# A change to a kernel

A Trainium2 kernel in raw Bass. Each change is traced through the code before it is run; then its result is given, and at the end why.

## The inputs

From the reference program:

~~~python
kernel_name = 'mk_conv_preact_d4_conv_nchw256_r4_29c0bb'
~~~

The reference program's inputs, by name, type and shape:

~~~text
x: float32 [16, 64, 16, 16]
L0_conv_od1_ca: float32 [16, 64]
L0_conv_od1_fs: float32 [64, 16]
L0_conv_od1_fc: float32 [64, 16]
L0_conv_od1_ff: float32 [64, 16]
L0_conv_od1_fw: float32 [64, 16]
L0_conv_od1_sp: float32 [1, 64, 3, 3]
L0_conv_od1_W: float32 [64, 64]
L0_conv_bn1_g: float32 [64]
L0_conv_bn1_b: float32 [64]
L0_conv_bn1_m: float32 [64]
L0_conv_bn1_v: float32 [64]
L0_conv_od2_ca: float32 [16, 64]
L0_conv_od2_fs: float32 [64, 16]
L0_conv_od2_fc: float32 [64, 16]
L0_conv_od2_ff: float32 [128, 16]
L0_conv_od2_fw: float32 [128, 16]
L0_conv_od2_sp: float32 [1, 64, 3, 3]
L0_conv_od2_W: float32 [128, 64]
L0_conv_bn2_g: float32 [128]
L0_conv_bn2_b: float32 [128]
L0_conv_bn2_m: float32 [128]
L0_conv_bn2_v: float32 [128]
L0_conv_proj_w: float32 [64, 128]
L0_conv_bn3_g: float32 [64]
L0_conv_bn3_b: float32 [64]
L0_conv_bn3_m: float32 [64]
L0_conv_bn3_v: float32 [64]
L0_conv_ca_w1: float32 [4, 64]
L0_conv_ca_w2: float32 [64, 4]
L0_conv_sa_w: float32 [1, 2, 7, 7]
L1_conv_Wk: float32 [64, 64]
L1_conv_bk: float32 [64]
L1_conv_Wq: float32 [64, 64]
L1_conv_bq: float32 [64]
L1_conv_Wv: float32 [64, 64]
L1_conv_bv: float32 [64]
L1_conv_Wr: float32 [64, 64]
L1_conv_br: float32 [64]
L1_conv_w_dw: float32 [64, 2]
L2_conv_W3: float32 [64, 64, 3, 3]
L2_conv_W1: float32 [64, 64]
L2_conv_b: float32 [64, 8]
L3_conv_w_qk: float32 [128, 64]
L3_conv_qk_g: float32 [128]
L3_conv_qk_b: float32 [128]
L3_conv_qk_m: float32 [128]
L3_conv_qk_v: float32 [128]
L3_conv_w_v: float32 [64, 64]
L3_conv_v_g: float32 [64]
L3_conv_v_b: float32 [64]
L3_conv_v_m: float32 [64]
L3_conv_v_v: float32 [64]
L3_conv_w_pe: float32 [64, 1, 5, 5]
L3_conv_pe_g: float32 [64]
L3_conv_pe_b: float32 [64]
L3_conv_pe_m: float32 [64]
L3_conv_pe_v: float32 [64]
L3_conv_w_proj: float32 [64, 64]
L3_conv_pr_g: float32 [64]
L3_conv_pr_b: float32 [64]
L3_conv_pr_m: float32 [64]
L3_conv_pr_v: float32 [64]
~~~

## The kernel

This version passes the check below. Parts that the changes do not touch are left out, as marked.

~~~python
from contextlib import ExitStack
import numpy as np
import concourse.bass as bass
from concourse import mybir
P = 128
C = 64
NB = 16
NP = NB // 2
W = 16
HW = W * W
CH = NP // 2
NK = HW // P
HEADS = 8
HD = C // HEADS
AREA = 4
AP_ = HW // AREA
NT = NP * AREA
MASKED = -1e30
# ... lines 19 to 25 stand in the diff
          ("Wk", 128), ("Wq", 128), ("Wv", 128), ("Wr", 128), ("bv_row", 128), ("bq_row", 128), ("w0_row", 128),
          ("w1_row", 128),
# ... lines 28 to 45 stand in the diff
def program(nc, x_in, const_in, shift_in, weight_in, param_in, out):
    F32 = mybir.dt.float32
    BF16 = mybir.dt.bfloat16
# ... lines 49 to 52 left out
    out_dram = out.rearrange("(t b) c h w -> (b c) t (h w)", b=2)
    const_at, const_n = places(CONST)
    weight_at, weight_n = places(WEIGHT)
    param_at, param_n = places(PARAM)
    with ExitStack() as ctx:
        def sb(name, cols, dt=F32):
            return ctx.enter_context(nc.sbuf_tensor(name, [P, cols], dt))[:, :]
        def sem(name):
            return ctx.enter_context(nc.semaphore(name))
        psum = ctx.enter_context(nc.psum_tensor("psum", [P, 8 * 512], F32))
        def bank(n, a=0, b=512):
            return psum[:, n * 512 + a:n * 512 + b]
        X = sb("X", NP * HW).rearrange("p (t n) -> p t n", t=NP)
        const = sb("const", const_n)
        weight = sb("weight", weight_n)
        param = sb("param", param_n)
        shift = sb("shift", NK * 324, BF16).rearrange("p (k y x) -> p k y x", k=NK, y=18)
        def cst(name):
            return const[:, const_at[name][0]:const_at[name][1]]
        def wt(name):
            return weight[:, weight_at[name][0]:weight_at[name][1]]
        def par(name):
            return param[:, param_at[name][0]:param_at[name][1]]
        ident = cst("ident")
        K7 = wt("K7").rearrange("p (k c n) -> p k c n", k=NK, c=2)
        lap = [None, cst("lap1").rearrange("p (k n) -> p k n", k=NK), cst("lap2").rearrange("p (k n) -> p k n", k=NK)]
# ... lines 79 to 85 stand in the diff
            small_bytes[0] += cols
# ... lines 87 to 93 stand in the diff
        gn_d, gn_d2, gn_ve, gn_rs, gn_nb = ([sm(NP) for _ in range(4)] for _ in range(5))
        xmean = sm(NP)
        ctx1, ctx2, gate1, gate2 = sm(NP), sm(NP), sm(4 * NP), sm(6 * NP)
        afw1, sa1, afw2, sa2 = sm(NP), sm(NP), sm(NB), sm(NB)
        hsum1, hsum3 = sm(NP), sm(NP)
        pooled = sm(2 * NP)
        mlp_r, mlp_s, cag = sm(2 * NP), sm(NP), sm(NP)
        sT = sm(2 * NK * NB).rearrange("p (c k i) -> p c k i", c=2, k=NK)
# ... lines 102 to 113 stand in the diff
            used[0] += cols
            assert used[0] <= AREA_COLS, used[0]
            return region[:, used[0] - cols:used[0]]
        FULL = NP * HW
        def pairs(cols=HW):
            return take(NP * cols).rearrange("p (t n) -> p t n", t=NP)
        used[0] = 0
        xn0, xs0, h1, hs1, h3, h4, x_add = (pairs() for _ in range(7))
        h2 = take(NB * HW).rearrange("p (t b n) -> p t b n", t=NP, b=2)
        wd1 = pairs(128)
        wd2 = pairs(128)
        wsps = [pairs(18) for _ in range(2)]
        taps_rest = [take(2 * NP * 18) for _ in range(2)]
        conv48 = [take(HW) for _ in range(2)]
        gate_map = [take(HW) for _ in range(3)]
        taps3 = [sb(f"taps3_{i}", 3 * 2 * NP * 18, BF16) for i in range(2)]
        used[0] = 0
        xn1 = pairs()
        xT = take(FULL).rearrange("p (k t c) -> p k t c", k=NK, t=NP)
        lT = [xT] + [take(FULL).rearrange("p (k t c) -> p k t c", k=NK, t=NP) for _ in range(2)]
        ek = pairs()
        ekT = take(FULL).rearrange("p (k t c) -> p k t c", k=NK, t=NP)
        vT = take(FULL).rearrange("p (t k c) -> p t k c", t=NP, k=NK)
        qT = take(FULL).rearrange("p (t k c) -> p t k c", t=NP, k=NK)
        q1 = xn1
        e_l = [pairs(), pairs(), ek]
        e_lT = [take(FULL).rearrange("p (k t c) -> p k t c", k=NK, t=NP) for _ in range(3)]
        att = take(NP * 384).rearrange("p (t s c) -> p t s c", t=NP, s=3)
        ctxT = pairs(128)
        mix = e_l[0][:, :, 0:128]
        mix2 = e_l[1][:, :, 0:128]
        wr_s = take(128)
# ... lines 146 to 168 stand in the diff
                 "sum2_mm map2_ready map2_mm hs1_ready y2_mm h2_ready y3_mm h3_ready pooled_ready mlp1_mm mlp1_ready "
                 "mlp2_mm cag_ready h4_ready h4T_mm sT_part sT_ready conv7_mm map3_ready map3_mm xadd_ready "
                 "k_mm kmax_ready kbias_ready ek_ready ekT_mm ekT_ready xT_mm xT_ready vT_mm vT_ready qT_mm ql_ready "
                 "qmax_ready qsub_ready qexp_ready qsum_ready qrec_ready qsm_ready q_mm q_ready "
                 "lT_mm lT_ready l_mm lmax_ready lbias_ready el_ready elT_mm elT_ready a_mm amask_ready ctxT_ready "
                 "amax_ready arec_ready att_ready cw_mm mix_step mix_ready y1out_mm rec1 "
                 "het_mm q3_mm q3_ready k3_mm k3_ready km_act km_dve km_pool v3_mm v3_ready twice_ready va_mm va_ready pe_mm acc_start acc_step "
# ... lines 176 to 182 stand in the diff
         sum2_mm, map2_ready, map2_mm, hs1_ready, y2_mm, h2_ready, y3_mm, h3_ready, pooled_ready, mlp1_mm, mlp1_ready,
         mlp2_mm, cag_ready, h4_ready, h4T_mm, sT_part, sT_ready, conv7_mm, map3_ready, map3_mm, xadd_ready,
         k_mm, kmax_ready, kbias_ready, ek_ready, ekT_mm, ekT_ready, xT_mm, xT_ready, vT_mm, vT_ready, qT_mm, ql_ready,
# ... lines 186 to 188 left out
         het_mm, q3_mm, q3_ready, k3_mm, k3_ready, km_act, km_dve, km_pool, v3_mm, v3_ready, twice_ready, va_mm, va_ready, pe_mm, acc_start, acc_step,
         s_mm, smax_ready, ssub_ready, e3_ready, e3T_mm, e3T_ready, o_mm, orec_ready, ob_ready, oT_mm, opp_ready,
         y3out_mm, xt_ready, yout_ready, dve_small, dve_gn) = (S[n] for n in names)
        x_ready = [sem(f"x{l}_ready") for l in range(1, 4)]
        gn_stat, gn_mv, gn_avg, gn_var, gn_pow, gn_coef, xn_ready = (
            sem(n)
            for n in ("gn_stat", "gn_mv", "gn_avg", "gn_var", "gn_pow", "gn_coef", "xn_ready"))
        ring = {"bulk": [0, 1, 2, 3, 4, 5], "small": [6, 7]}
        claimed = {"bulk": 0, "small": 0}
        reader = {}
        where = {}
        def claim(pe, key, sem_of_reader, value, kind="bulk"):
            n = ring[kind][claimed[kind] % len(ring[kind])]
            claimed[kind] += 1
            if n in reader:
                pe.wait_ge(*reader[n])
            reader[n] = (sem_of_reader, value)
            where[key] = n
            return n
        block = ctx.enter_context(nc.Block())
        @block.tensor
        def _(pe):
            mm, tr = nc.tensor.matmul, nc.tensor.transpose
            def group_means(l, g):
                pe.wait_ge(gn_mv, NP * l + 4 * (g + 1))
                n = claim(pe, ("gn", l, g), gn_coef, 2 * l + g + 1, "small")
                mm(bank(n, 0, 8), cst("pairavg"), mv[l][:, 4 * g:4 * g + 4, :].rearrange("p t s -> p (t s)"),
# ... lines 216 to 219 left out
            def gated_conv(i, src, src_ready, ctx_, ctx_src, ca, gates, n_gates, sems):
# ... lines 221 to 223 left out
                mm(bank(n, 0, NP)[0:32, :], wt(ca), ctx_src, start=True, stop=True).then_inc(ctx_mm_, 1)
# ... lines 225 to 242 left out
                for k in range(NK):
                    for tap in range(9):
                        dy, dx = tap // 3, tap % 3
# ... lines 246 to 280 left out
            def y2(t):
                pe.wait_ge(hs1_ready, t // 2 + 1)
                for b in range(2):
                    n = claim(pe, ("y2", t, b), h2_ready, 2 * t + b + 1)
                    half = slice(64 * b, 64 * b + 64)
                    mm(bank(n, 0, HW), wd2[half, t, :], hs1[half, t, :], start=True, stop=True).then_inc(y2_mm, 1)
# ... lines 287 to 298 left out
            pe.wait_ge(pooled_ready, CH + 1)
            n = claim(pe, "mlp1", mlp1_ready, 1, "small")
            mm(bank(n, 0, 2 * NP)[0:8, :], wt("caw1"), pooled, start=True, stop=True).then_inc(mlp1_mm, 1)
            pe.wait_ge(mlp1_ready, 2)
            n = claim(pe, "mlp2", cag_ready, 1, "small")
            mm(bank(n, 0, NP), wt("caw2")[0:8, :], mlp_s[0:8, :], start=True, stop=True).then_inc(mlp2_mm, 1)
# ... lines 305 to 394 left out
            def context_out(t):
                pe.wait_ge(ctxT_ready, t + 1)
                n = claim(pe, ("cw", t), mix_ready, t + 1, "small")
                mm(bank(n, 0, 128), ctxT[:, t, :], wr_s, start=True, stop=True).then_inc(cw_mm, 1)
# ... lines 399 to 406 left out
            def out1(t):
# ... lines 408 to 410 left out
                mm(bank(n, 0, HW), mix2[:, t, :], q1[:, t, :], start=True, stop=True).then_inc(y1out_mm, 1)
            for g in range(2):
                group_means(1, g)
            pe.wait_ge(row_ready, 1)
# ... lines 415 to 436 left out
            pe.wait_ge(hetw_ready, 1)
            for j in range(CH):
                pe.wait_ge(xn_ready, 2 * NP + 2 * j + 2)
                n = claim(pe, ("het", j), x_ready[2], 2 * j + 2)
                for tap in range(9):
                    dy, dx = tap // 3, tap % 3
                    last = mm(bank(n), W3[:, tap, :], xn_pad[:, 2 * j:2 * j + 2, dy:dy + W, dx:dx + W],
# ... lines 444 to 447 left out
            def block3_in(j):
                pe.wait_ge(xn_ready, 3 * NP + 2 * j + 2)
                xj = xn3[:, 2 * j:2 * j + 2, :].rearrange("p t n -> p (t n)")
                for key, w, mm_sem, ready, v in (("q3", "qW", q3_mm, q3_ready, 2 * j + 2),
                                                 ("k3", "kW", k3_mm, k3_ready, j + 1),
                                                 ("v3", "vW", v3_mm, v3_ready, j + 1)):
                    n = claim(pe, (key, j), ready, v)
                    mm(bank(n), wt(w), xj, start=True, stop=True).then_inc(mm_sem, 1)
            def block3_v(j):
                pe.wait_ge(v3_ready, j + 1)
                pe.wait_ge(twice_ready, 4 * (j + 1))
                for t in (2 * j, 2 * j + 1):
                    n = claim(pe, ("va", t), va_ready, 2 * t + 2)
                    for a in range(AREA):
# ... lines 462 to 473 stand in the diff
                    pe.wait_ge(q3_ready, 2 * j + 2)
                    pe.wait_ge(km_act, KM_ACT * (j + 1))
                    pe.wait_ge(km_dve, KM_DVE * (j + 1))
                n = claim(pe, ("s", u), ssub_ready, u + 1)
                mm(bank(n), qb[:, u, :, :].rearrange("p b n -> p (b n)"),
                   km[:, j % 2, u % 8, :, :].rearrange("p h m -> p (h m)"), start=True, stop=True).then_inc(s_mm, 1)
            def probs_T(u):
                pe.wait_ge(e3_ready, u + 1)
                n = claim(pe, ("e3T", u), e3T_ready, u + 1)
                for hp in range(HEADS // 2):
                    last = tr(bank(n, hp * 128, (hp + 1) * 128), e3[:, u % NE, hp * 128:(hp + 1) * 128], ident)
                last.then_inc(e3T_mm, 1)
            def values3(u):
                pe.wait_ge(e3T_ready, u + 1)
# ... lines 488 to 494 stand in the diff
                    last = mm(dst[:, :, 2 * hp:2 * hp + 2, :].rearrange("p b h e -> p b (h e)"),
                              e3T[:, u % NE, hp * 128:(hp + 1) * 128],
# ... lines 497 to 499 left out
            def back3(t):
                pe.wait_ge(ob_ready, 4 * t + 4)
                n = claim(pe, ("oT", t), opp_ready, t + 1)
                for a in range(AREA):
                    last = mm(bank(n, a * AP_, (a + 1) * AP_), ob[:, (4 * t + a) % 8, :, :].rearrange("p b c -> p (b c)"),
                              cst("fold"), start=True, stop=True)
                last.then_inc(oT_mm, 1)
            def out3(t):
                pe.wait_ge(opp_ready, t + 1)
# ... lines 509 to 524 stand in the diff
                    values3(u - 3)
                if u >= 8 and u % 4 == 0:
                    back3(u // 4 - 2)
# ... lines 528 to 530 left out
        def _(dve):
# ... lines 532 to 545 left out
            def gn_variance(l, g):
# ... lines 547 to 550 left out
                c = slice(4 * g, 4 * g + 4)
                step(v.tensor_tensor(gn_d[l][:, c], mv[l][:, c, 0], avg[:, :, 0], ALU.subtract))
                step(v.tensor_tensor(gn_d2[l][:, c], gn_d[l][:, c], gn_d[l][:, c], ALU.mult))
                v.scalar_tensor_tensor(out=gn_ve[l][:, c], in0=gn_d2[l][:, c], scalar=GN_EPS, in1=avg[:, :, 1],
                                       op0=ALU.add, op1=ALU.add).then_inc(gn_var, 1)
            def gn_coefs(l, g):
# ... lines 557 to 560 left out
                v.scalar_tensor_tensor(out=gn_nb[l][:, c], in0=avg[:, :, 0], scalar=-1.0, in1=gn_rs[l][:, c],
                                       op0=ALU.mult, op1=ALU.mult).then_inc(gn_coef, 1)
            def gn_apply(l, t, dst):
                dve.wait_ge(gn_coef, 2 * l + t // 4 + 1)
                src = X[:, t, :]
                if len(dst.shape) == 3:
                    src = src.rearrange("p (y x) -> p y x", y=W)
# ... lines 568 to 570 left out
            v.tensor_scalar(bn_ve, par("v"), 1e-5, None, ALU.add).then_inc(bn_ve_ready, 1)
# ... lines 572 to 577 left out
            for g in range(2):
                gn_coefs(0, g)
                c = slice(4 * g, 4 * g + 4)
                v.tensor_tensor(xmean[:, c], gn_d[0][:, c], gn_rs[0][:, c], ALU.mult).then_inc(xmean_ready, 1)
            for t in range(NP):
                gn_apply(0, t, xn0[:, t, :])
            dve.wait_ge(bn_pow_ready, 1)
            step(v.tensor_tensor(bn_s, par("g"), bn_ve, ALU.mult))
            step(v.tensor_tensor(bn_t, par("m"), bn_s, ALU.mult))
            v.tensor_tensor(bn_t, par("b"), bn_t, ALU.subtract).then_inc(bn_ready, 1)
            dve.wait_ge(bn_ready, 1)
            def gated(i, n_gates, xsrc, xdst, Wname, wsp, wd, sems, scale):
# ... lines 590 to 595 left out
                v.tensor_tensor(wsps[i], wt(wsp).unsqueeze(1).broadcast_to([P, NP, 18]),
                                gate[:, 0:NP].unsqueeze(2).broadcast_to([P, NP, 18]), ALU.mult).then_inc(dyn_ready_, 1)
# ... lines 598 to 616 left out
                for j in range(CH):
                    dve.wait_ge(map_mm_, j + 1)
                    v.tensor_tensor(xdst[:, 2 * j:2 * j + 2, :].rearrange("p t n -> p (t n)"),
                                    xsrc[:, 2 * j:2 * j + 2, :].rearrange("p t n -> p (t n)"),
                                    bank(where[("map", i, j)]), ALU.mult).then_inc(xs_ready_, 1)
# ... lines 622 to 625 left out
            v.tensor_tensor(w0br, par("w0"), par("br"), ALU.mult).then_inc(bias_ready, 1)
            v.tensor_reduce(hb_sum, par("hb"), X_AXIS, ALU.add).then_inc(bias_ready, 1)
            step(v.tensor_tensor(W3, W3, cst("het").unsqueeze(1).broadcast_to([P, 9, 128]), ALU.mult))
            step(v.tensor_scalar(cst("het"), cst("het"), -1.0, 1.0, ALU.mult, ALU.add))
            step(v.tensor_tensor(wt("Wc"), wt("Wc"), cst("het"), ALU.mult))
            v.tensor_tensor(W3[:, 4, :], W3[:, 4, :], wt("Wc"), ALU.add).then_inc(hetw_ready, 1)
# ... lines 632 to 638 left out
            v.tensor_scalar(pooled[:, 0:NP], hsum3, 1.0 / HW, None, ALU.mult).then_inc(pooled_ready, 1)
# ... lines 640 to 643 left out
            v.tensor_tensor(mlp_s[0:8, :], mlp_r[0:8, 0:NP], mlp_r[0:8, NP:2 * NP], ALU.add).then_inc(mlp1_ready, 1)
            dve.wait_ge(cag_ready, 1)
            for t in range(NP):
                v.tensor_scalar(h4[:, t, :], h3[:, t, :], cag[:, t:t + 1], None, ALU.mult).then_inc(h4_ready, 1)
            for j in range(CH):
                dve.wait_ge(h4T_mm, j + 1)
                src = bank(where[("h4T", j)]).rearrange("p (q k b c) -> p q k b c", q=2, k=NK, b=2)
# ... lines 651 to 655 left out
            dve.wait_ge(sT_part, 2 * CH)
            v.tensor_scalar(sT[:, 0, :, :], sT[:, 0, :, :], 1.0 / C, None, ALU.mult).then_inc(sT_ready, 1)
            for j in range(CH):
                dve.wait_ge(map3_mm, j + 1)
                c = slice(2 * j, 2 * j + 2)
                v.tensor_tensor(x_add[:, c, :].rearrange("p t n -> p (t n)"), h4[:, c, :].rearrange("p t n -> p (t n)"),
                                bank(where[("map", 2, j)]), ALU.mult).then_inc(xadd_ready, 1)
                dve.wait_ge(xadd_ready, j + 1)
                v.tensor_tensor(X[:, c, :], X[:, c, :], x_add[:, c, :], ALU.add).then_inc(x_ready[0], 1)
# ... lines 665 to 676 left out
            v.tensor_tensor(wr_s, wt("Wr"), wt("w0_row"), ALU.mult).then_inc(row_ready, 1)
            def keys_max(j):
# ... lines 679 to 681 left out
                step(v.tensor_scalar(kmax[:, c], kmax[:, c], par("bk"), None, ALU.add))
                v.tensor_scalar(kbias[:, c], kmax[:, c], -1.0, par("bk"), ALU.mult, ALU.add).then_inc(kbias_ready, 1)
            def level_max(j, s):
                c = slice(2 * j, 2 * j + 2)
                if s == 0:
                    src = xn1[:, c, :]
                    dve.wait_ge(xn_ready, 1 * NP + 2 * j + 2)
                else:
                    stepn = j * 2 + s - 1
                    dve.wait_ge(l_mm, stepn + 1)
                    src = bank(where[("l", stepn)]).rearrange("p (t n) -> p t n", t=2)
                step(v.tensor_reduce(lmax[s][:, c], src, X_AXIS, ALU.max))
                v.tensor_scalar(lbias[s][:, c], lmax[s][:, c], -1.0, None, ALU.mult).then_inc(lbias_ready, 1)
            def tokens(j):
                c = slice(2 * j, 2 * j + 2)
                for key, mm_sem, dst, row, ready in (("qT", qT_mm, qT, "bq_row", ql_ready), ("vT", vT_mm, vT, "bv_row", vT_ready)):
                    dve.wait_ge(mm_sem, j + 1)
                    v.tensor_tensor(dst[:, c, :, :].rearrange("p t k c -> p (t k) c"),
                                    bank(where[(key, j)]).rearrange("p (t c) -> p t c", t=4),
                                    wt(row).unsqueeze(1).broadcast_to([P, 4, 128]), ALU.add).then_inc(ready, 1)
# ... lines 702 to 716 left out
            def scores_in(t):
                dve.wait_ge(a_mm, t + 1)
                n = where[("a", t)]
                v.tensor_tensor(att[:, t, :, :], bank(n, 0, 384).rearrange("p (s c) -> p s c", s=3),
                                cst("apart").unsqueeze(1).broadcast_to([P, 3, 128]), ALU.add).then_inc(amask_ready, 1)
                v.tensor_tensor(ctxT[:, t, :], bank(n, 384, 512), cst("own"), ALU.mult).then_inc(ctxT_ready, 1)
# ... lines 723 to 726 left out
                v.scalar_tensor_tensor(out=abias[:, t, :], in0=amax[:, t, :], scalar=-1.0, in1=lrec[:, t, :],
                                       op0=ALU.mult, op1=ALU.mult).then_inc(arec_ready, 1)
            def mixing(t):
# ... lines 730 to 738 left out
                v.scalar_tensor_tensor(out=mix2[:, t, :], in0=bank(where[("cw", t)], 0, 128), scalar=krec[:, t:t + 1],
                                       in1=mix[:, t, :], op0=ALU.mult, op1=ALU.add).then_inc(mix_ready, 1)
            def add_out1(t):
                dve.wait_ge(y1out_mm, t + 1)
                v.scalar_tensor_tensor(out=X[:, t, :], in0=bank(where[("y1out", t)], 0, HW), scalar=w0br,
                                       in1=X[:, t, :], op0=ALU.add, op1=ALU.add).then_inc(x_ready[1], 1)
                gn_stats(2, t, x_ready[1], t + 1)
            dve.wait_ge(bias_ready, 2)
# ... lines 747 to 763 left out
            dve.wait_ge(zero_ready, 1)
            next_norm(2, lambda t: xn_pad[:, t, 1:17, 1:17])
            for j in range(CH):
                dve.wait_ge(het_mm, j + 1)
                n = where[("het", j)]
                for q in range(2):
                    t = 2 * j + q
                    v.scalar_tensor_tensor(out=X[:, t, :], in0=bank(n, q * HW, (q + 1) * HW), scalar=hb_sum,
                                           in1=X[:, t, :], op0=ALU.add, op1=ALU.add).then_inc(x_ready[2], 1)
                for t in (2 * j, 2 * j + 1):
                    gn_stats(3, t, x_ready[2], t + 1)
                if j % 2:
                    gn_aggr(3, j // 2)
            next_norm(3, lambda t: xn3[:, t, :])
            def masked_keys(j):
                dve.wait_ge(k3_ready, j + 1)
# ... lines 780 to 786 stand in the diff
                if t == 0:
                    dve.wait_ge(zero3_ready, 6)
                src = bank(where[("va", t)]).rearrange("p (a g h d) -> p a g h d", a=AREA, g=8, h=2)
                for hh in range(2):
# ... lines 791 to 817 stand in the diff
                v.tensor_tensor(s_sub[:, u % NE, :].rearrange("p (h m) -> p h m", h=HEADS), src,
                                smax[:, u, :].unsqueeze(2).broadcast_to([P, HEADS, AP_]), ALU.subtract)\
                    .then_inc(ssub_ready, 1)
            def normalise(w):
# ... lines 822 to 824 left out
                src = bank(where[("o", w)]).rearrange("p (t r) -> p t r", t=2)[:, :, 0:144]\
                    .rearrange("p t (b h e) -> p t b h e", b=2, h=HEADS)
                for b in range(2):
                    half = slice(64 * b, 64 * b + 64)
                    v.reciprocal(orec[half, 2 * w:2 * w + 2, :], src[half, :, b, :, 8]).then_inc(orec_ready, 1)
                for b in range(2):
                    half = slice(64 * b, 64 * b + 64)
                    dve.wait_ge(orec_ready, 2 * w + b + 1)
                    at = (2 * w) % 8
                    v.tensor_tensor(ob[half, at:at + 2, b, :].rearrange("p t (h d) -> p t h d", h=HEADS),
                                    src[half, :, b, :, 0:8],
                                    orec[half, 2 * w:2 * w + 2, :].unsqueeze(3).broadcast_to([64, 2, HEADS, HD]),
# ... lines 837 to 876 stand in the diff
                    add_pos(u // 4 - 2)
                if u >= 8 and u % 4 == 3:
                    add_out3(u // 4 - 2)
        @block.scalar
        def _(act):
            a = nc.scalar
            def gates(i, n_gates, gate, sems, tag):
# ... lines 884 to 889 left out
                a.activation(gate_map[i][0:NB, :], bank(where[("sum", i)], 0, HW)[0:NB, :], ACT.Sigmoid)\
# ... lines 891 to 907 left out
            def silu3(t):
                act.wait_ge(y3_mm, t + 1)
                a.activation(h3[:, t, :], bank(where[("y3", t)], 0, HW), ACT.Silu, scale=bn_s[:, BN3:BN3 + 1],
# ... lines 911 to 919 left out
            a.activation(gate_map[2][0:NB, :], bank(where["conv7"], 0, HW)[0:NB, :], ACT.Sigmoid).then_inc(map3_ready, 1)
# ... lines 921 to 931 left out
            def exp_level(j, s):
# ... lines 933 to 935 left out
                for q in range(2):
                    t = 2 * j + q
                    if s == 0:
                        src = xn1[:, t, :]
                    else:
                        src = bank(where[("l", j * 2 + s - 1)], q * HW, (q + 1) * HW)
# ... lines 942 to 983 left out
            def block3_qkv(j):
                act.wait_ge(q3_mm, j + 1)
                if j == 0:
                    act.wait_ge(zero3_ready, 6)
                src = bank(where[("q3", j)]).rearrange("p (t n) -> p t n", t=8)
                for b in range(2):
                    half = slice(64 * b, 64 * b + 64)
# ... lines 991 to 997 stand in the diff
                             bank(where[("v3", j)]).rearrange("p (t y x) -> p t y x", t=2, y=W), ACT.Identity,
                             scale=bn_s[:, BNV:BNV + 1], bias=bn_t[:, BNV:BNV + 1]).then_inc(v3_ready, 1)
                act.wait_ge(k3_ready, j + 1)
# ... lines 1001 to 1007 stand in the diff
                if u >= NE:
                    act.wait_ge(e3T_mm, u - NE + 1)
                a.activation(e3[:, u % NE, :], s_sub[:, u % NE, :], ACT.Exp, scale=HD ** -0.5).then_inc(e3_ready, 1)
# ... lines 1011 to 1015 left out
            def shifted_input(t):
                act.wait_ge(xn_ready, 3 * NP + t + 1)
                a.activation(X[:, t, :], X[:, t, :], ACT.Identity, bias=bn_t[:, BNPR:BNPR + 1]).then_inc(xt_ready, 1)
            block3_qkv(0)
# ... lines 1020 to 1026 stand in the diff
                if u >= 2:
                    probs_out(u - 2)
        @block.gpsimd
        def _(pool):
            g_ = nc.gpsimd
            g_.memset(half_neg, -0.5).then_inc(half_ready, 1)
            def gn_power(l):
                for g in range(2):
                    pool.wait_ge(gn_var, 2 * l + g + 1)
                    c = slice(4 * g, 4 * g + 4)
                    g_.tensor_tensor(gn_rs[l][:, c], gn_ve[l][:, c], half_neg[:, 0:4], ALU.pow).then_inc(gn_pow, 1)
            pool.wait_ge(half_ready, 1)
            gn_power(0)
            pool.wait_ge(bn_ve_ready, 1)
            g_.tensor_tensor(bn_ve, bn_ve, half_neg, ALU.pow).then_inc(bn_pow_ready, 1)
            g_.memset(xn_pad.rearrange("p t y x -> p (t y x)"), 0.0).then_inc(zero_ready, 1)
            g_.memset(v_pad.rearrange("p t y x -> p (t y x)"), 0.0).then_inc(zero3_ready, 1)
# ... lines 1044 to 1051 stand in the diff
            g_.memset(qb.rearrange("p t b n -> p (t b n)"), 0.0).then_inc(zero3_ready, 1)
            g_.memset(va.rearrange("p t b h e -> p (t b h e)"), 0.0).then_inc(zero3_ready, 1)
            g_.memset(ob.rearrange("p t b c -> p (t b c)"), 0.0).then_inc(zero3_ready, 1)
            for hh in range(2):
                pool.wait_ge(zero3_ready, 4 + hh)
                half = slice(64 * hh, 64 * hh + 64)
                ones = va[half, :, :, :, :].rearrange("p t b (g h) e -> p (t b g) h e", h=2)
                g_.memset(ones[:, :, hh, 8], 1.0).then_inc(zero3_ready, 1)
            pool.wait_ge(zero3_ready, 6)
            gn_power(3)
            for j in range(CH):
                pool.wait_ge(v3_ready, j + 1)
                if j:
                    pool.wait_ge(va_mm, 2 * j)
                for t in (2 * j, 2 * j + 1):
                    at = 4 * (t % 2)
                    for r in range(2):
                        g_.tensor_copy(v_twice[:, at:at + 4, r, :].rearrange("p t (y x) -> p t y x", y=4),
                                       v_pad[:, t, 2:18, 2:18].rearrange("p (t y) x -> p t y x", t=4))\
                            .then_inc(twice_ready, 1)
        @block.sync
        def _(sp):
            for j in range(CH):
                sp.dma_start(X[:, 2 * j:2 * j + 2, :], x_dram[:, 2 * j:2 * j + 2, :]).then_inc(x_loaded[j], 16)
                if j == 0:
                    sp.dma_start(param, param_in).then_inc(param_loaded, 16)
            sp.dma_start(const, const_in).then_inc(const_loaded, 16)
            cut = weight_at["K7"][0]
# ... lines 1080 to 1089 stand in the diff
    out[:k, :m] = w
    out[k:, m:] = w
    return out
def pack(table, parts):
    at, n = places(table)
    out = np.zeros((P, n), np.float32)
    for name, (a, b) in at.items():
        w = np.asarray(parts[name])
# ... lines 1098 to 1100 left out
def constants():
    i = np.arange(P)
    same_group = (i[:, None] // 2 == i[None] // 2) * 0.5
    own = (i[:, None] // C == i[None] // C) * 1.0
    y, x = np.divmod(np.arange(HW), W)
    def blur(ksize, sigma):
        a = np.arange(ksize, dtype=np.float64) - (ksize - 1) / 2.0
        g = np.exp(-a ** 2 / (2.0 * sigma ** 2))
        g = g / g.sum()
        k2 = (g[:, None] * g[None, :]).astype(np.float32).astype(np.float64)
        r = ksize // 2
        dy, dx = y[:, None] - y[None] + r, x[:, None] - x[None] + r
        inside = (dy >= 0) & (dy < ksize) & (dx >= 0) & (dx < ksize)
        return np.where(inside, k2[np.clip(dy, 0, ksize - 1), np.clip(dx, 0, ksize - 1)], 0.0)
    b1 = blur(3, 1.6)
    b2 = b1 @ blur(5, 1.6 * 2.0 ** (1.0 / 3.0))
    def chunks(m):
        return m.reshape(NK, P, -1).transpose(1, 0, 2).reshape(P, -1)
    het = ((i[:, None] % C) // (C // 8) - i[None] % C) % 2 == 0
    spread = np.zeros((NB, NP, P))
    for t in range(NP):
        for b in range(2):
            spread[2 * t + b, t, b * C:(b + 1) * C] = 1.0
    const = pack(CONST, {
# ... lines 1125 to 1131 stand in the diff
def layout(i):
    def col(a):
        return np.tile(np.asarray(a).reshape(-1, 1), (P // np.asarray(a).size, 1))
    def row(a):
        return np.broadcast_to(np.tile(np.asarray(a), 2), (P, P))
    o1, o2 = "L0_conv_od1_", "L0_conv_od2_"
    gates2 = [two(i[o2 + k].T) for k in ("fs", "fc")]
    for k in ("ff", "fw"):
        for b in range(2):
            g = np.zeros((32, P), np.float32)
            g[16 * b:16 * b + 16] = i[o2 + k].T
            gates2.append(g)
    y, x = np.divmod(np.arange(HW), W)
    ky, kx = y[:, None] - y[None] + 3, x[:, None] - x[None] + 3
    beyond = (ky < 0) | (ky > 6) | (kx < 0) | (kx > 6)
    k7 = i["L0_conv_sa_w"][0][:, np.clip(ky, 0, 6), np.clip(kx, 0, 6)].copy()
    k7[:, beyond] = 0.0
    k7 = k7.reshape(2, NK, P, HW).transpose(2, 1, 0, 3).reshape(P, -1)
    w3 = i["L2_conv_W3"]
    weight = pack(WEIGHT, {
        "ca1": two(i[o1 + "ca"].T), "gates1": np.concatenate([two(i[o1 + k].T) for k in ("fs", "fc", "ff", "fw")], 1),
        "sp1": two(i[o1 + "sp"][0].reshape(C, 9)), "W1": two(i[o1 + "W"].T),
        "ca2": two(i[o2 + "ca"].T), "gates2": np.concatenate(gates2, 1),
        "sp2": two(i[o2 + "sp"][0].reshape(C, 9)), "W2": np.tile(i[o2 + "W"].T, (2, 1)),
# ... lines 1156 to 1159 left out
        "W3": np.concatenate([two(w3[:, :, t // 3, t % 3].T) for t in range(9)], 1), "Wc": two(i["L2_conv_W1"].T),
        "qW": two(i["L3_conv_w_qk"][:C].T), "kW": two(i["L3_conv_w_qk"][C:].T), "vW": two(i["L3_conv_w_v"].T),
        "pW": two(i["L3_conv_w_proj"].T)})
# ... lines 1163 to 1173 stand in the diff
    from concourse.bass_utils import run_bass_kernel_spmd
    i = {k: np.asarray(a) for k, a in inputs.items()}
    const, shift = constants()
    weight, param = layout(i)
    arrays = {"x": np.ascontiguousarray(i["x"]), "const_in": const, "shift_in": shift, "weight_in": weight,
# ... lines 1179 to 1182 left out
    out = nc.dram_tensor("out", (NB, C, W, W), mybir.dt.float32, kind="ExternalOutput").ap()
# ... lines 1184 to 1186 left out
~~~

## The check

Each version is built for the chip and then run in the instruction-level simulator with its race detector on. The run must end, and the outputs must be finite and agree with the reference within bounds. A version can fail by a data race, a semaphore race, a deadlock, NaN or inf, wrong values, a read of memory that it has not written, or a refusal by the build. The simulator fills memory that was never written with NaN and refuses most reads of bytes that still belong to an earlier tile.

## Change 1, to the kernel above

~~~diff
--- before.py
+++ after.py
@@ -19,7 +19,7 @@
 BF16_ONE = 0x3F80
 GN_EPS = 1e-5
 CONST = [("ident", 128), ("pairavg", 128), ("own", 128), ("apart", 128), ("fold", 64), ("lap1", 2 * HW),
-         ("lap2", 2 * HW), ("headmask", HEADS), ("het", 128), ("spread", NP * 128), ("sumparts", NB)]
+         ("lap2", 2 * HW), ("headmask", HEADS), ("het", 128), ("spread", NP * 128), ("sumparts", NB), ("eye4", 32)]
 WEIGHT = [("ca1", 32), ("gates1", 4 * 128), ("sp1", 18), ("W1", 128),
           ("ca2", 32), ("gates2", 6 * 128), ("sp2", 18), ("W2", 128), ("proj", 64), ("caw1", 8), ("caw2", 128),
           ("K7", NK * 2 * HW),
@@ -28,18 +28,20 @@
           ("W3", 9 * 128), ("Wc", 128),
           ("qW", 128), ("kW", 128), ("vW", 128), ("pW", 128)]
 BN1, BN2, BN3, BNQ, BNK, BNV, BNPE, BNPR = range(8)
-NBN = 8
-PARAM = [("g", NBN), ("b", NBN), ("m", NBN), ("v", NBN), ("bk", 1), ("br", 1), ("w0", 1), ("hb", 8), ("pe", 25)]
+PE_HALF = 8
+NBN = 10
+PARAM = [("g", NBN), ("b", NBN), ("m", NBN), ("v", NBN), ("bk", 1), ("br", 1), ("w0", 1), ("hb", 8), ("pe", 25), ("pe4", 10)]
 def places(table):
     at, out = 0, {}
     for name, n in table:
         out[name] = (at, at + n)
         at += n
     return out, at
-PE_TAPS = 9
+PE_ROWS = 4
 KM_ACT = 3
 KM_DVE = HEADS - KM_ACT
-TAPS5 = [(dy, dx) for dy in range(5) for dx in range(5)]
+DVE_TAPS = [(dy, dx) for dy in range(PE_ROWS, 5) for dx in range(5)]
+ND = len(DVE_TAPS)
 def level_step(j, s):
     g, jj = divmod(j, 2)
     return 6 * g + (jj if s == 0 else 2 + 2 * jj + s - 1)
@@ -79,7 +81,7 @@
         W3 = wt("W3").rearrange("p (t o) -> p t o", t=9)
         xn_pad = sb("xn_pad", NP * 324).rearrange("p (t y x) -> p t y x", t=NP, y=18)
         v_pad = sb("v_pad", NP * 400).rearrange("p (t y x) -> p t y x", t=NP, y=20)
-        diag = sb("diag", PE_TAPS * 128).rearrange("p (t o) -> p t o", t=PE_TAPS)
+        w4 = sb("w4", 2 * 5 * 32).rearrange("p (h x o) -> p h x o", h=2, x=5)
         small_bytes = [0]
         small = sb("small", 1200)
         def sm(cols):
@@ -87,7 +89,7 @@
             assert small_bytes[0] <= 1200
             return small[:, small_bytes[0] - cols:small_bytes[0]]
         bn_s, bn_t, bn_ve = sm(NBN), sm(NBN), sm(NBN)
-        half_neg = sm(8)
+        half_neg = sm(NBN)
         w0br, hb_sum = sm(1), sm(1)
         stats = [sm(NP * 6).rearrange("p (t s) -> p t s", t=NP) for _ in range(4)]
         mv = [sm(NP * 2).rearrange("p (t s) -> p t s", t=NP) for _ in range(4)]
@@ -102,12 +104,12 @@
         kmax, kbias, ksum, krec = sm(NP), sm(NP), sm(NP), sm(NP)
         lmax, lbias = ([sm(NP) for _ in range(3)] for _ in range(2))
         lsum, lrec = (sm(3 * NP).rearrange("p (t s) -> p t s", t=NP) for _ in range(2))
-        pe_w = sm(25)
+        pe_w, pe4_w = sm(25), sm(10)
         amax, abias, asum, arec = (sm(3 * NP).rearrange("p (t s) -> p t s", t=NP) for _ in range(4))
         qmax, qsum, qrec = (sm(NP * NK * 2) for _ in range(3))
         smax = sb("smax", NT * HEADS).rearrange("p (t h) -> p t h", t=NT)
         orec = sb("orec", NT * HEADS).rearrange("p (t h) -> p t h", t=NT)
-        AREA_COLS = 32300
+        AREA_COLS = 33400
         region = sb("region", AREA_COLS)
         used = [0]
         def take(cols):
@@ -146,23 +148,24 @@
         used[0] = 0
         xn3 = pairs()
         qb = take(NT * 128).rearrange("p (t b n) -> p t b n", t=NT, b=2)
-        k3 = pairs()
+        k3 = take(2 * 512).rearrange("p (s n) -> p s n", s=2)
         km = take(2 * 8 * 512).rearrange("p (s t h m) -> p s t h m", s=2, t=8, h=HEADS)
         va = take(NT * 144).rearrange("p (t b h e) -> p t b h e", t=NT, b=2, h=HEADS, e=9)
         NE = 3
         s_sub = take(NE * 512).rearrange("p (r n) -> p r n", r=NE)
         e3 = take(NE * 512).rearrange("p (r n) -> p r n", r=NE)
         e3T = take(NE * 512).rearrange("p (r n) -> p r n", r=NE)
-        acc = pairs()
         ob = take(8 * 128).rearrange("p (t b c) -> p t b c", t=8, b=2)
-        opp = take(2 * HW).rearrange("p (r n) -> p r n", r=2)
-        yout = pairs()
+        acc, opp, yout = (xn_pad.rearrange("p t y x -> p (t y x)")[:, a * HW:b * HW].rearrange("p (s n) -> p s n", n=HW)
+                          for a, b in ((0, 4), (4, 6), (6, 10)))
+        v4 = take(2 * 4 * 2 * 320).rearrange("p (s c t y x) -> p s c t y x", s=2, c=4, t=2, y=16)
         v_twice = take(8 * 2 * AP_).rearrange("p (t r m) -> p t r m", t=8, r=2)
         x_loaded = [sem(f"x_loaded{j}") for j in range(CH)]
         const_loaded, param_loaded, w_early, w_late, shift_loaded = (
             sem(n) for n in ("const_loaded", "param_loaded", "w_early", "w_late", "shift_loaded"))
-        stored = sem("stored")
-        names = ("half_ready bn_ve_ready bn_pow_ready bias_ready bn_ready row_ready zero_ready zero3_ready diag_ready hetw_ready "
+        stored = [sem(f"stored{r}") for r in range(4)]
+        v4_ready = [sem(f"v4_ready{r}") for r in range(2)]
+        names = ("half_ready bn_ve_ready bn_pow_ready bias_ready bn_ready row_ready zero_ready zero3_ready diag_ready pe4_ready hetw_ready "
                  "xmean_ready ctx1_mm ctx1_ready gate1_mm gate1_ready dyn1_ready taps1_mm split1 split1_ready conv1_mm conv1_ready "
                  "sum1_mm map1_ready map1_mm xs0_ready y1_mm h1_ready "
                  "ctx2_mm ctx2_ready gate2_mm gate2_ready dyn2_ready taps2_mm split2 split2_ready conv2_mm conv2_ready "
@@ -176,7 +179,7 @@
                  "s_mm smax_ready ssub_ready e3_ready e3T_mm e3T_ready o_mm orec_ready ob_ready oT_mm opp_ready "
                  "y3out_mm xt_ready yout_ready dve_small dve_gn").split()
         S = {n: sem(n) for n in names}
-        (half_ready, bn_ve_ready, bn_pow_ready, bias_ready, bn_ready, row_ready, zero_ready, zero3_ready, diag_ready, hetw_ready,
+        (half_ready, bn_ve_ready, bn_pow_ready, bias_ready, bn_ready, row_ready, zero_ready, zero3_ready, diag_ready, pe4_ready, hetw_ready,
          xmean_ready, ctx1_mm, ctx1_ready, gate1_mm, gate1_ready, dyn1_ready, taps1_mm, split1, split1_ready, conv1_mm, conv1_ready,
          sum1_mm, map1_ready, map1_mm, xs0_ready, y1_mm, h1_ready,
          ctx2_mm, ctx2_ready, gate2_mm, gate2_ready, dyn2_ready, taps2_mm, split2, split2_ready, conv2_mm, conv2_ready,
@@ -462,12 +465,15 @@
                         last = tr(bank(n, a * 128, (a + 1) * 128), v_twice[:, (4 * t + a) % 8, :, :].rearrange("p r m -> p (r m)"),
                                   ident)
                     last.then_inc(va_mm, 1)
-                for t in (2 * j, 2 * j + 1):
-                    n = claim(pe, ("pe", t), acc_start, t + 1)
-                    for i, (dy, dx) in enumerate(TAPS5[:PE_TAPS]):
-                        last = mm(bank(n, 0, HW), diag[:, i, :], v_pad[:, t, dy:dy + W, dx:dx + W],
-                                  start=(i == 0), stop=(i == PE_TAPS - 1))
-                    last.then_inc(pe_mm, 1)
+            def block3_pos(j):
+                pe.wait_ge(v4_ready[j % 2], 16 * 16 * (j // 2 + 1))
+                n = claim(pe, ("pe", j), acc_start, 2 * j + 2)
+                for dx in range(5):
+                    for c in range(4):
+                        last = mm(bank(n)[32 * c:32 * c + 32, :], w4[:, c % 2, dx, :],
+                                  v4[:, j % 2, c, :, :, dx:dx + W], start=(dx == 0), stop=(dx == 4),
+                                  tile_position=(0, 32 * c))
+                last.then_inc(pe_mm, 1)
             def scores3(u):
                 j = u // 8
                 if u % 8 == 0:
@@ -488,7 +494,7 @@
                 if u % 4 == 0:
                     pe.wait_ge(va_ready, 2 * (u // 4) + 2)
                 if u % 2 == 0:
-                    claim(pe, ("o", u // 2), ob_ready, 2 * (u // 2) + 2)
+                    claim(pe, ("o", u // 2), ob_ready, 2 * (u // 2) + 2, "small")
                 n = where[("o", u // 2)]
                 dst = bank(n, (u % 2) * 256, (u % 2) * 256 + 144).rearrange("p (b h e) -> p b h e", b=2, h=HEADS)
                 for hp in range(HEADS // 2):
@@ -509,16 +515,19 @@
                 n = claim(pe, ("y3out", t), yout_ready, t + 1)
                 mm(bank(n, 0, HW), wt("pW"), opp[:, t % 2, :], start=True, stop=True).then_inc(y3out_mm, 1)
             block3_in(0)
-            pe.wait_ge(diag_ready, PE_TAPS)
+            pe.wait_ge(diag_ready, 3)
             pe.wait_ge(zero3_ready, 6)
             block3_v(0)
+            block3_pos(0)
             for u in range(NT + 8):
                 if u < NT:
                     scores3(u)
-                if u % 8 == 3 and u // 8 + 1 < CH:
+                if u % 8 == 2 and u // 8 + 1 < CH:
                     block3_in(u // 8 + 1)
-                if u % 8 == 5 and u // 8 + 1 < CH:
+                if u % 8 == 4 and u // 8 + 1 < CH:
                     block3_v(u // 8 + 1)
+                if u % 8 == 6 and u // 8 + 1 < CH:
+                    block3_pos(u // 8 + 1)
                 if 2 <= u < NT + 2:
                     probs_T(u - 2)
                 if 3 <= u < NT + 3:
@@ -780,7 +789,7 @@
                 if j >= 2:
                     dve.wait_ge(s_mm, 8 * (j - 1))
                 for h in range(KM_ACT, HEADS):
-                    v.tensor_scalar(km[:, j % 2, :, h, :], k3[:, 2 * j:2 * j + 2, :].rearrange("p t (a m) -> p (t a) m", a=AREA),
+                    v.tensor_scalar(km[:, j % 2, :, h, :], k3[:, j % 2, :].rearrange("p (t m) -> p t m", t=8),
                                     cst("headmask")[:, h:h + 1], None, ALU.mult).then_inc(km_dve, 1)
             def values_in(t):
                 dve.wait_ge(va_mm, t + 1)
@@ -791,27 +800,29 @@
                     half = slice(64 * hh, 64 * hh + 64)
                     dst = va[half, 4 * t:4 * t + 4, :, :, :].rearrange("p t b (g h) e -> p t (b g) h e", h=2)
                     v.tensor_copy(dst[:, :, :, hh, 0:8], src[half, :, :, hh, :]).then_inc(va_ready, 1)
-            DVE_TAPS = TAPS5[PE_TAPS:]
-            ND = len(DVE_TAPS)
             def tap(t, i):
                 dy, dx = DVE_TAPS[i]
                 win = v_pad[:, t, dy:dy + W, dx:dx + W]
-                a = acc[:, t, :].rearrange("p (y x) -> p y x", y=W)
+                a = acc[:, t % 4, :].rearrange("p (y x) -> p y x", y=W)
                 if i == 0:
-                    dve.wait_ge(pe_mm, t + 1)
-                    prev, done_sem = bank(where[("pe", t)], 0, HW).rearrange("p (y x) -> p y x", y=W), acc_start
+                    dve.wait_ge(pe_mm, t // 2 + 1)
+                    q = t % 2
+                    prev = bank(where[("pe", t // 2)], q * HW, (q + 1) * HW).rearrange("p (y x) -> p y x", y=W)
+                    done_sem = acc_start
                 else:
                     if i == 1:
                         dve.wait_ge(acc_start, t + 1)
                     else:
-                        dve.wait_ge(acc_step, (ND - 1) * t + i - 1)
+                        dve.wait_ge(acc_step, (ND - 1) * 2 * (t // 2) + 2 * (i - 2) + t % 2 + 1)
                     prev, done_sem = a, acc_step
-                v.scalar_tensor_tensor(out=a, in0=win, scalar=pe_w[:, PE_TAPS + i:PE_TAPS + i + 1], in1=prev,
+                v.scalar_tensor_tensor(out=a, in0=win, scalar=pe_w[:, 5 * PE_ROWS + i:5 * PE_ROWS + i + 1], in1=prev,
                                        op0=ALU.mult, op1=ALU.add).then_inc(done_sem, 1)
-            def softmax_in(u):
+            def softmax_max(u):
                 dve.wait_ge(s_mm, u + 1)
                 src = bank(where[("s", u)]).rearrange("p (h m) -> p h m", h=HEADS)
                 v.tensor_reduce(smax[:, u, :], src, X_AXIS, ALU.max).then_inc(smax_ready, 1)
+            def softmax_in(u):
+                src = bank(where[("s", u)]).rearrange("p (h m) -> p h m", h=HEADS)
                 dve.wait_ge(smax_ready, u + 1)
                 if u >= NE:
                     dve.wait_ge(e3_ready, u - NE + 1)
@@ -837,40 +848,45 @@
                                     ALU.mult).then_inc(ob_ready, 1)
             def add_pos(t):
                 dve.wait_ge(oT_mm, t + 1)
-                dve.wait_ge(acc_step, (ND - 1) * (t + 1))
+                dve.wait_ge(acc_step, (ND - 1) * 2 * (t // 2 + 1) - 1 + t % 2)
                 if t >= 2:
                     dve.wait_ge(y3out_mm, t - 1)
                 v.scalar_tensor_tensor(out=opp[:, t % 2, :], in0=bank(where[("oT", t)], 0, HW), scalar=bn_t[:, BNPE:BNPE + 1],
-                                       in1=acc[:, t, :], op0=ALU.add, op1=ALU.add).then_inc(opp_ready, 1)
+                                       in1=acc[:, t % 4, :], op0=ALU.add, op1=ALU.add).then_inc(opp_ready, 1)
             def add_out3(t):
                 dve.wait_ge(y3out_mm, t + 1)
                 dve.wait_ge(xt_ready, t + 1)
-                v.scalar_tensor_tensor(out=yout[:, t, :], in0=bank(where[("y3out", t)], 0, HW),
+                if t >= 4:
+                    dve.wait_ge(stored[t % 4], 16 * (t // 4))
+                v.scalar_tensor_tensor(out=yout[:, t % 4, :], in0=bank(where[("y3out", t)], 0, HW),
                                        scalar=bn_s[:, BNPR:BNPR + 1], in1=X[:, t, :], op0=ALU.mult, op1=ALU.add)\
                     .then_inc(yout_ready, 1)
-            dve.wait_ge(diag_ready, PE_TAPS + 1)
+            dve.wait_ge(diag_ready, 3)
             masked_keys(0)
             for t in range(2):
                 values_in(t)
             for t in range(2):
                 tap(t, 0)
-            todo = [(t, i) for t in range(NP) for i in range(1, ND)]
+            todo = [(2 * j + q, i) for j in range(CH) for i in range(1, ND) for q in range(2)]
             done = 0
             for u in range(NT + 8):
-                if u % 8 == 6 and u // 8 + 1 < CH:
-                    j = u // 8 + 1
+                j = u // 8 + 1
+                if u % 8 == 5 and j < CH:
                     for t in (2 * j, 2 * j + 1):
                         values_in(t)
+                if u % 8 == 7 and j < CH:
                     for t in (2 * j, 2 * j + 1):
                         tap(t, 0)
                 if u < NT:
-                    softmax_in(u)
-                if u % 8 == 4 and u // 8 + 1 < CH:
-                    masked_keys(u // 8 + 1)
+                    softmax_max(u)
                 want = min(len(todo), (u + 1) * len(todo) // NT)
                 while done < want:
                     tap(*todo[done])
                     done += 1
+                if u < NT:
+                    softmax_in(u)
+                if u % 8 == 3 and j < CH:
+                    masked_keys(j)
                 if u >= 5 and u % 2 == 1 and (u - 5) // 2 < NT // 2:
                     normalise((u - 5) // 2)
                 if u >= 8 and u % 4 == 1:
@@ -991,7 +1007,7 @@
                     a.activation(qb[half, 8 * j:8 * j + 8, b, :], src[half, :, :], ACT.Identity,
                                  scale=bn_s[half, BNQ:BNQ + 1], bias=bn_t[half, BNQ:BNQ + 1]).then_inc(q3_ready, 1)
                 act.wait_ge(k3_mm, j + 1)
-                a.activation(k3[:, 2 * j:2 * j + 2, :].rearrange("p t n -> p (t n)"), bank(where[("k3", j)]), ACT.Identity,
+                a.activation(k3[:, j % 2, :], bank(where[("k3", j)]), ACT.Identity,
                              scale=bn_s[:, BNK:BNK + 1], bias=bn_t[:, BNK:BNK + 1]).then_inc(k3_ready, 1)
                 act.wait_ge(v3_mm, j + 1)
                 a.activation(v_pad[:, 2 * j:2 * j + 2, 2:18, 2:18],
@@ -1001,7 +1017,7 @@
                 if j >= 2:
                     act.wait_ge(s_mm, 8 * (j - 1))
                 for h in range(KM_ACT):
-                    a.activation(km[:, j % 2, :, h, :], k3[:, 2 * j:2 * j + 2, :].rearrange("p t (a m) -> p (t a) m", a=AREA),
+                    a.activation(km[:, j % 2, :, h, :], k3[:, j % 2, :].rearrange("p (t m) -> p t m", t=8),
                                  ACT.Copy, scale=cst("headmask")[:, h:h + 1]).then_inc(km_act, 1)
             def exp3(u):
                 act.wait_ge(ssub_ready, u + 1)
@@ -1020,7 +1036,7 @@
             for u in range(NT + 2):
                 if u < NT:
                     exp3(u)
-                if u % 8 == 4 and u // 8 + 1 < CH:
+                if u % 8 == 2 and u // 8 + 1 < CH:
                     block3_qkv(u // 8 + 1)
                 if u % 4 == 1 and u // 4 < NP:
                     shifted_input(u // 4)
@@ -1044,8 +1060,13 @@
             pool.wait_ge(bn_ready, 1)
             g_.tensor_scalar(pe_w, par("pe"), bn_s[:, BNPE:BNPE + 1], None, ALU.mult).then_inc(diag_ready, 1)
             pool.wait_ge(diag_ready, 1)
-            for i in range(PE_TAPS):
-                g_.tensor_scalar(diag[:, i, :], ident, pe_w[:, i:i + 1], None, ALU.mult).then_inc(diag_ready, 1)
+            for h in range(2):
+                c = slice(5 * h, 5 * h + 5)
+                g_.tensor_scalar(pe4_w[:, c], par("pe4")[:, c], bn_s[:, PE_HALF + h:PE_HALF + h + 1], None, ALU.mult)\
+                    .then_inc(pe4_ready, 1)
+                pool.wait_ge(pe4_ready, h + 1)
+                g_.tensor_tensor(w4[:, h, :, :], cst("eye4").unsqueeze(1).broadcast_to([P, 5, 32]),
+                                 pe4_w[:, c].unsqueeze(2).broadcast_to([P, 5, 32]), ALU.mult).then_inc(diag_ready, 1)
             gn_power(1)
             gn_power(2)
             pool.wait_ge(x_ready[1], NP)
@@ -1080,10 +1101,24 @@
             sp.dma_start(weight[:, 0:cut], weight_in[:, 0:cut]).then_inc(w_early, 16)
             sp.dma_start(shift.rearrange("p k y x -> p (k y x)"), shift_in.bitcast(BF16)).then_inc(shift_loaded, 16)
             sp.dma_start(weight[:, cut:weight_n], weight_in[:, cut:weight_n]).then_inc(w_late, 16)
+            def shifted_values(j):
+                sp.wait_ge(v3_ready, j + 1)
+                if j >= 2:
+                    sp.wait_ge(pe_mm, j - 1)
+                for c in range(4):
+                    for s in range(PE_ROWS):
+                        sp.dma_start(v4[32 * s:32 * s + 32, j % 2, c, :, :, :],
+                                     v_pad[32 * c:32 * c + 32, 2 * j:2 * j + 2, s:s + W, :]).then_inc(v4_ready[j % 2], 16)
+            sp.wait_ge(x_ready[1], NP)
+            shifted_values(0)
+            shifted_values(1)
             for t in range(NP):
+                if t % 2 == 1 and t // 2 + 2 < CH:
+                    shifted_values(t // 2 + 2)
                 sp.wait_ge(yout_ready, t + 1)
-                sp.dma_start(out_dram[:, t, :], yout[:, t, :]).then_inc(stored, 16)
-            sp.wait_ge(stored, 16 * NP)
+                sp.dma_start(out_dram[:, t, :], yout[:, t % 4, :]).then_inc(stored[t % 4], 16)
+            for r in range(4):
+                sp.wait_ge(stored[r], 16 * NP // 4)
 def two(w):
     k, m = w.shape
     out = np.zeros((2 * k, 2 * m), np.float32)
@@ -1125,7 +1160,7 @@
         "ident": np.eye(P), "pairavg": same_group, "own": own, "apart": (1.0 - own) * MASKED,
         "fold": np.concatenate([np.eye(64)] * 2), "lap1": chunks(np.eye(HW) - b1), "lap2": chunks(b1 - b2),
         "headmask": (i[:, None] % C // HD == np.arange(HEADS)[None]) * 1.0, "het": het * own,
-        "spread": spread.reshape(NB, -1), "sumparts": np.concatenate([np.eye(NB)] * 3)})
+        "spread": spread.reshape(NB, -1), "sumparts": np.concatenate([np.eye(NB)] * 3), "eye4": np.concatenate([np.eye(32)] * 4)})
     pad = np.zeros((HW, 18, 18))
     pad[np.arange(HW), y + 1, x + 1] = 1.0
     return const, chunks(pad.reshape(HW, -1) * BF16_ONE).astype(np.uint16)
@@ -1163,11 +1198,15 @@
     def norms(k):
         qk = i["L3_conv_qk_" + k]
         cols = [i[f"L0_conv_bn{n}_{k}"] for n in (1, 2, 3)] + [qk[:C], qk[C:]]
-        return np.concatenate([col(a) for a in cols + [i[f"L3_conv_{n}_{k}"] for n in ("v", "pe", "pr")]], 1)
+        cols += [i[f"L3_conv_{n}_{k}"] for n in ("v", "pe", "pr")]
+        pe = i["L3_conv_pe_" + k]
+        return np.concatenate([col(a) for a in cols + [pe[:32], pe[32:]]], 1)
+    pe4 = i["L3_conv_w_pe"].reshape(2, 32, 5, 5)[:, :, :PE_ROWS].transpose(2, 1, 0, 3).reshape(P, 10)
     param = pack(PARAM, {
         **{k: norms(k) for k in "gbmv"}, "bk": col(i["L1_conv_bk"]), "br": col(i["L1_conv_br"]),
         "w0": col(i["L1_conv_w_dw"][:, 0]), "hb": np.tile(i["L2_conv_b"], (2, 1)),
-        "pe": np.tile(i["L3_conv_w_pe"].reshape(C, 25), (2, 1))})
+        "pe": np.tile(i["L3_conv_w_pe"].reshape(C, 25), (2, 1)),
+        "pe4": pe4})
     return weight, param
 def kernel(**inputs):
     import concourse.bacc as bacc
~~~

### Trace

1. Hunks in order.
- Tables: `eye4` (32 columns) joins CONST, NBN goes 8→10, `pe4` (10) joins PARAM, `DVE_TAPS` becomes row dy=4, and ND=5.
- `diag` is replaced by `w4` (2×5×32); `half_neg` grows; `pe4_w` is new; AREA_COLS becomes 33400.
- Block 3 area: `k3` has two slots, `acc`/`opp`/`yout` move onto `xn_pad`, and `v4` is new.
- Semaphores: `stored[4]`, `v4_ready[2]`, `pe4_ready`.
- PE: `block3_pos` is new, "o" claims move to the small ring, and the `block3_in`/`block3_v` calls move.
- DVE: `masked_keys` slot, `tap`, softmax split, `add_pos`, `add_out3` and the loop order change.
- ACT: `k3` slot, and qkv moves to u%8==2.
- Pool: builds `w4`. SP: shift DMAs and stores. Host: `eye4`, extra norms, `pe4`.

2. Does space hold? Block 3 area in columns: xn3 2048, qb 4096, k3 1024, km 8192, va 4608, three rings 4608, ob 1024, v4 5120, v_twice 1024. The sum is 31744, under 33400. `small` sums to 1093 with `pe4_w`, under 1200.
SBUF bytes: region 133600, X 8192, const 2808×4=11232, weight 5676×4=22704, param 344, shift 1296, xn_pad 10368, v_pad 12800, w4 1280, small 4800, smax and orec 2048, taps3 3456. The total is 212120, plus a few bytes of rounding. The Trainium skill's SBUF page leaves about 208 KiB, roughly 212,800 bytes, per partition. It fits by about 700 bytes, which is thin.

3. Are the new weights right? `pe4` goes [h,k,dy,dx] → [dy,k,h,dx], so partition 32s+k holds row s of channel 32h+k at column 5h+dx. `bn_s[:, 8+h]` holds that half's scale tiled over 32, because `norms` appends `pe[:32], pe[32:]`. `w4` is eye4 times that value. The bn chain covers 10 columns, and `half_neg` is set over all 10. `par("pe4")` and `eye4` are read after `bn_ready`, which DVE raises after the parameter load and after group averages that need `pairavg` from the const load. `pool.wait_ge(pe4_ready, h + 1)` orders Pool's own write and read. `diag_ready` ends at 1+2=3, as PE and DVE both wait.

4. Does `v4` carry the right window? A DMA copies `v_pad[32c:32c+32, 2j:2j+2, s:s+W, :]`, 2×16×20=640 elements, to `v4[32s:...]`, also 640. Partition comes from dim 0 on both sides. Tap column dx reads `[dx:dx+W]`, giving 2×256=512 output columns, one bank. Contracting 128 partitions sums the four rows. Output quadrant c holds batch c//2, half c%2, matching `w4[:, c % 2]`. Row 4 follows on DVE with `pe_w[20+i]`, and i=0..4 is in order.

5. Do the four interleaved groups destroy each other's bits? Each writes a different quadrant, and the Trainium skill's PSUM page makes clearing per bank × written quadrant. dx=0 starts each, and dx=1..4 add. The positions (0,32c) agree with output starts 0/32/64/96 and operand start 0. Different column tiles may share a bank. The increment sits on the last matmul, and matmuls complete in order.

6. DMA counts: 16 copies ×16 = 256 per j. PE waits 256 for j=0,1 and 512 for j=2,3. Could j=2's increments fill j=0's wait? SP waits `pe_mm >= 1` before j=2, which is after PE consumed 256. For j=3 it waits 2. That same wait protects the `v4` slot being overwritten. Source `v_pad` is covered by `v3_ready >= j+1`; ACT waited `zero3_ready` 6 first, so the borders are zeroed.

7. Old occupants of `v4` (columns 25600–30720) are e_lT, att and ctxT. `sp.wait_ge(x_ready[1], NP)` follows all `y1out_mm`, which follow the matmuls and the mixing that read them. `v_twice` now overlaps `wr_s`; Pool's `x_ready[1]` wait covers that.

8. `acc`, `opp`, `yout` on `xn_pad`: 10×256=2560 of 2592. The last readers are the het matmuls, and DVE waited `het_mm` for every j before block 3, so its writes are ordered. The three subranges are disjoint.

9. Slot reuse. `acc`: `tap(4,0)`,`tap(5,0)` at DVE u=15 follow `add_pos(0)` at 9 and `add_pos(1)` at 13. `tap(6,0)`,`tap(7,0)` at 23 follow 17 and 21. `k3`: ACT writes slot 0 for j=2 after `k3_mm>=3`. PE issued that at u=10, after `scores3(8)` waited `km_dve` 10, so `masked_keys(0)` has read it. For j=3, `scores3(16)` waited 15. `yout`: t=4 waits `stored[0]>=16`, raised only by store 0; store 4 needs `yout_ready` 5. The final waits are 32 each.

10. Tap counts. There are 32 items, one per u. For (t,i), the predecessor (t,i-1) is increment 8(t//2)+2(i-2)+t%2+1, exactly the wait. For t=0, i=4 is increment 7 and `add_pos(0)` waits 7. For t=1 it is 8 and 8. For t=7: 8·4-1+1=32.

11. Could the bulk ring of six deadlock? By hand: q0 k0 v0 va0 va1 pe0 | s0 s1 s2 q1 k1 v1 | T0 s3 T1 s4 va2 va3 | T2 s5 T3 s6 pe1 T4 | s7 T5 s8 T6 oT0 s9 | T7 s10 q2 k2 v2 T8.
- v1 waits `acc_start` 2, the DVE taps before the loop, which need `pe_mm` 1 and the j=0 DMAs only.
- s4 waits ACT's q3 at u=2, available after `ssub_ready` 3.
- pe1 (PE u=6) waits va2's reader at DVE u=5.
- oT0 (PE u=8) waits `acc_start` 4 from DVE u=7, which needs pe1.
- v2 (PE u=10) waits `opp_ready` 1 from DVE u=9, which needs oT0 from PE u=8.

None points forward. "o" alternates banks 6 and 7: o2 at PE u=7 waits `ob_ready` 2, given at DVE u=5.

12. SP order: shift(2) sits behind store 0, needing DVE u=11. PE needs it at u=14. DVE u=11 needs `y3out_mm` 1; the PE line that calls `out3` is left out, so its exact u is not seen. If it stands at u%4==2, u=10 precedes 14. Shift(3) sits behind store 2 (DVE u=19), before PE u=22. Past that, pe2 follows va5's reader at DVE u=13, and T14 follows `acc_start` 6 at DVE u=15. Both point backwards.

13. The softmax split: `softmax_in` still waits `smax_ready`, and the bank's claim is freed by `ssub_ready`, after both reads. `masked_keys(1)` at DVE u=3 needs ACT u=2. `values_in(2)` at u=5 needs PE u=4. These close.

14. Weighing: no fault is found. The riskiest new access is the SBUF-to-SBUF refill of `v4` for j=2, closed by `sp.wait_ge(pe_mm, j - 1)` and the per-slot `v4_ready`. The residual risks are the thin SBUF margin and the unseen `out3` call. A pass is forecast.

Verdict before the run: it passes the check (chance of passing: 86 in 100).

### Result

The version passed the check.

## Why change 1 passed

A near version deadlocked:

~~~text
DeadlockException: Deadlock detected!
simulate(): machine quiescent with 15 timeline(s) still parked — deadlock:
  Core 0: PE waits for DVE, DVE waits for PE.
  Core 0: PE is stuck at I-1034 (Matmult, kernel.py:516): ob_ready (Sem237) is 6 and must be >= 8. DVE I-2386 (TensorTensor, kernel.py:845) would add 1, but comes 12 instructions after I-2369, where DVE is stuck; 25 more instructions would add to it.
  Core 0: DVE is stuck at I-2369 (TensorReduce, kernel.py:823): s_mm (Sem229) is 11 and must be >= 12. PE I-1036 (Matmult, kernel.py:484) would add 1, but comes 1 instruction after I-1034, where PE is stuck; 20 more instructions would add to it.
[cut]
~~~

From that version to this one:

~~~diff
--- before.py
+++ after.py
@@ -495,5 +495,5 @@
                     pe.wait_ge(va_ready, 2 * (u // 4) + 2)
                 if u % 2 == 0:
-                    claim(pe, ("o", u // 2), ob_ready, 2 * (u // 2) + 2)
+                    claim(pe, ("o", u // 2), ob_ready, 2 * (u // 2) + 2, "small")
                 n = where[("o", u // 2)]
                 dst = bank(n, (u % 2) * 256, (u % 2) * 256 + 144).rearrange("p (b h e) -> p b h e", b=2, h=HEADS)
~~~

The easiest place to break is the recycling of PSUM banks. `claim` makes PE wait for the reader of a bank's previous owner, and the engine of that reader, DVE or ACT, must be able to reach it without newer PE work.

In the near version "o" shared the six bulk banks. `("o", 3)` is claimed in `values3(6)` at PE u=9. Then s10, q2, k2, v2 and T8 follow, and y3out 0 is the sixth claim, so it gets the same bank. It therefore waits `ob_ready` 8. The message shows the PE `Matmult` stuck at 6 of 8.

DVE raises 7 and 8 in `normalise(3)` at u=11, after `softmax_max(11)`. That call needs `s_mm` 12, which comes from `scores3(11)`, queued behind the stuck matmul: 11 of 12.

The passing line puts "o" on "small". From w=2 on, each "o" claim at PE u=2w+3 then waits only for `normalise(w-2)` at DVE u=2w+1. The y3out 0 claim instead inherits T7's bank, freed by `e3T_ready` 8, which rests on scores PE has already issued. The rule is the code's own in-order queues plus `claim`; the cycle is the message's.

On a chip. No chip run of this version is shown, and a pass in the simulator leaves that open.

The trace in hindsight. Step 11 decided it: its bulk order recounts correctly, and "o2 at PE u=7 waits `ob_ready` 2, given at DVE u=5" is right. Its printed sequence stops at T8, just before the y3out 0 claim where the near version hung, so that claim was not traced; it takes T7's bank. Step 12 rested on a left-out call, "If it stands at u%4==2". The near message supports this: `s_mm` is 11 and `scores3(11)` comes next, so `out3(0)` runs at PE u=10. The build's success settles step 2's thin margin, 212120 bytes against about 212,800.

To carry over. When claims are added to or moved between rings of PSUM banks shared by in-order queues, list the claims through the late output stages too, and check that each inherited reader comes before any wait for matmuls not yet issued.
